# A change to a kernel

A Trainium2 kernel in raw Bass. Each change is traced through the code before it is run; then its result is given, and at the end why.

## The inputs

From the reference program:

~~~python
kernel_name = 'mk_decoder_postln_d1_seqx_r8_197fe4'
~~~

The reference program's inputs, by name, type and shape:

~~~text
x: float32 [16, 56, 256]
ctx_1024: float32 [16, 1500, 128]
L0_attn_Wq: float32 [16, 256, 16]
L0_attn_bq: float32 [16, 16]
L0_attn_Wk: float32 [16, 256, 16]
L0_attn_bk: float32 [16, 16]
L0_attn_Wv: float32 [16, 256, 16]
L0_attn_bv: float32 [16, 16]
L0_attn_Wo: float32 [256, 256]
L0_attn_bo: float32 [256]
L0_xattn_Wq: float32 [256, 2048]
L0_xattn_Wk: float32 [128, 2048]
L0_xattn_Wv: float32 [128, 2048]
L0_xattn_Wo: float32 [2048, 256]
L0_xattn_gq: float32 [128]
L0_xattn_gk: float32 [128]
L0_ffn_proj1: float32 [1024, 256]
L0_ffn_proj1_bias: float32 [1024]
L0_ffn_proj2: float32 [256, 1024]
L0_ffn_proj2_bias: float32 [256]
L0_ffn_gate_w: float32 [256, 8]
~~~

## The kernel

This version passes the check below. Parts that the changes do not touch are left out, as marked.

~~~python
import concourse.bass as bass
from concourse import mybir
from contextlib import ExitStack
F32 = mybir.dt.float32
F32R = mybir.dt.float32r
ALU = mybir.AluOpType
ACT = mybir.ActivationFunctionType
AX = mybir.AxisListType
B, T, E = 16, 56, 256
C, SK = 128, 1500
NH, HD = 16, 16
XH, XD = 16, 128
FF = 1024
P = 128
TOK = B * T
NT = TOK // P
EC = E // P
KT = 12
KP = SK // KT
UH = 8
UW = UH * T
LN_EPS = 1e-5
RMS_EPS = 1e-5
bass_max = bass.bass_isa.ReduceOp.max
TABLES = "natural_log_exp_and_others"
def overlay(nc, name, shape, dt=F32):
    with nc.sbuf_tensor(name, shape, dt) as t:
        return t
def rsqrt_refine(dve, link, y, a, t, gain=1.0):
    link(dve.tensor_tensor(t, y, y, ALU.mult))
    link(dve.tensor_tensor(t, t, a, ALU.mult))
    link(dve.tensor_scalar(t, t, -0.5, 1.5, ALU.mult, ALU.add))
    return dve.scalar_tensor_tensor(y, y, gain, t, ALU.mult, ALU.mult)
def linker(dve, sem):
    n = [0]
    def link(ins):
        n[0] += 1
        ins.then_inc(sem, 1)
        dve.wait_ge(sem, n[0])
    return link
def self_attention(nc, a, ident, gains, x_nat, xT, x1T_hi, x1T_lo, qo, wk_parts, xq_lo, vo_stored):
    ctx = ExitStack()
    with ctx:
        def sb(name, shape, dt=F32):
            return ctx.enter_context(nc.sbuf_tensor(name, shape, dt))
        def sem(name):
            return ctx.enter_context(nc.semaphore(name))
        PAIRS = B // 2
        NP = 4
# ... lines 50 to 59 left out
        vbd = sb("sa_vbd", [P, B, NH // 2, 2 * HD])
# ... lines 61 to 72 left out
        ps = ctx.enter_context(nc.psum_tensor("sa_ps", [P, 8, 512], F32))
# ... lines 74 to 79 left out
        WQ_PART = EC * XH * XD // PAIRS
# ... lines 81 to 83 left out
        WARM = 3
        VO_BESIDE = {5: (0, 1), 6: (2, 3)}
        OUT_BESIDE = {6: (0, 1), 7: (2, 3)}
        warm_set, k_loaded = sem("sa_warm_set"), sem("sa_k_loaded")
        cleared, xb_ready = sem("sa_cleared"), sem("sa_xb_ready")
        qT_mm, kT_mm, v_mm, qT_ready, kT_ready, v_low, v_high = (
            sem("sa_qT_mm"), sem("sa_kT_mm"), sem("sa_v_mm"), sem("sa_qT_ready"), sem("sa_kT_ready"),
# ... lines 91 to 101 left out
        GROUPS = (0, 4), (4, NT)
# ... lines 103 to 124 left out
        def _(pool):
            pool.memset(qT[:, :, TOK:TOK + 8], 0.0).then_inc(cleared, 1)
            pool.memset(vbd[:, :, :, :], 0.0).then_inc(cleared, 1)
            pool.memset(probs[:, :, :, :], 0.0).then_inc(cleared, 1)
            def shift(p):
                pr = probs[:, p % NP, :, 0:T]
                pool.wait_ge(max_ready, p + 1)
                pool.tensor_tensor(pr, pr, rmax[:, p % NP, :].unsqueeze(2).broadcast_to([P, NH, T]),
                                   ALU.subtract).then_inc(shifted, 1)
            def norm(p):
                pr = probs[:, p % NP, :, 0:T]
                pool.wait_ge(sum_ready, p + 1)
                pool.tensor_tensor(pr, pr, rsum[:, p % 2, :].unsqueeze(2).broadcast_to([P, NH, T]),
                                   ALU.mult).then_inc(normed, 1)
            for p in range(3):
                shift(p)
            norm(0)
            for p in range(PAIRS):
                if p + 1 < PAIRS:
                    norm(p + 1)
                if p + 3 < PAIRS:
                    shift(p + 3)
                if p == 5:
                    pool.wait_ge(x_loaded, 32)
# ... lines 149 to 152 left out
        def _(act):
# ... lines 154 to 160 left out
            for m in range(4):
                i, n = divmod(m, 2)
                act.wait_ge(qT_mm, m + 1)
                act.activation(qT[:, i, n * UW:(n + 1) * UW], ps[:, m, 0:UW], ACT.Identity,
                               bias=bias[:, 0, i:i + 1]).then_inc(qT_ready, 1)
            def take_v(m):
                act.wait_ge(v_mm, m + 1)
                if m == 0:
                    act.wait_ge(cleared, 2)
                act.activation(vbd[0:T, 4 * m:4 * m + 4, :, 0:HD],
                               ps[0:T, m, :].rearrange("p (b g d) -> p b g d", b=4, d=HD),
                               ACT.Copy).then_inc(v_low, 1)
            def exp(p):
                pr = probs[:, p % NP, :, 0:T]
                act.wait_ge(shifted, p + 1)
                act.activation(pr, pr, ACT.Exp).then_inc(exped, 1)
            def take_pT(p):
                act.wait_ge(pT_mm, p + 1)
                if p >= 2:
                    act.wait_ge(y_mm, p - 1)
                act.activation(pT[:, p % 2, :, :], ps[:, 0:2, :].rearrange("p k (g q) -> p (k g) q", q=P),
                               ACT.Copy).then_inc(pT_ready, 1)
            def take_y(p):
                act.wait_ge(y_mm, p + 1)
                for i in range(EC):
                    act.activation(yT[:, i, 2 * p * T:2 * (p + 1) * T], ps[:, 2 + p % 2, i * 128:i * 128 + 2 * T],
                                   ACT.Identity, bias=bias[:, 2, i:i + 1]).then_inc(yT_ready, 1)
            def take_vo(m):
                act.wait_ge(vo_mm, m + 1)
                act.activation(vo[:, m * 2 * E:(m + 1) * 2 * E], ps[:, 6 + m % 2, :], ACT.Copy).then_inc(vo_ready, 1)
            def table(g):
                tiles = slice(*GROUPS[g])
                act.wait_ge(ln_table, g + 1)
                act.activation(lnl[:, tiles], lna[:, tiles], ACT.Ln).then_inc(ln_log, 1)
                act.wait_ge(ln_log, g + 1)
                act.activation(lny[:, tiles], lnl[:, tiles], ACT.Exp, scale=-0.5).then_inc(ln_est, 1)
            def x1T_high(n):
                act.wait_ge(x1T_mm, n + 1)
                act.activation(x1T_hi[:, :, n * P:(n + 1) * P],
                               ps[:, n % 4, 0:EC * P].rearrange("p (k t) -> p k t", k=EC),
                               ACT.Copy).then_inc(hi_ready, 1)
            for m in range(4):
                take_v(m)
                if m < 3:
                    exp(m)
# ... lines 206 to 225 left out
            take_vo(6)
            take_vo(7)
            for n in range(*GROUPS[1]):
                x1T_high(n)
        @block.vector
        def _(dve):
            link = linker(dve, dve_chain)
            dve.memset(pT[:, 0, 0:4, :], 0.0).then_inc(warm_set, 1)
            dve.wait_ge(bias_loaded, 48)
            for m in range(4):
                i, n = divmod(m, 2)
                dve.wait_ge(kT_mm, m + 1)
                for par in range(2):
                    dve.tensor_scalar(kT2[:, i, par, n * UW:(n + 1) * UW], ps[:, 4 + m, 0:UW],
                                      bias[:, 1, i:i + 1], parity[:, par:par + 1],
                                      ALU.add, ALU.mult).then_inc(kT_ready, 1)
            def take_v(m):
                dve.wait_ge(v_mm, m + 1)
                dve.tensor_copy(vbd[64:64 + T, 4 * m:4 * m + 4, :, HD:2 * HD],
                                ps[64:64 + T, m, :].rearrange("p (b g d) -> p b g d", b=4, d=HD)
                                ).then_inc(v_high, 1)
            def head_rows(p):
                dve.wait_ge(s_mm, p + 1)
                if p == 0:
                    dve.wait_ge(cleared, 3)
                if p >= NP:
                    dve.wait_ge(pT_mm, p - NP + 1)
                for i in range(EC):
                    for o in range(2):
                        col = 2 * T * i + T * o
                        dve.scalar_tensor_tensor(
                            probs[:, p % NP, 8 * i + o:8 * i + 8:2, 0:T], ps[:, 4:8, col:col + T], HD ** -0.5,
                            causal[:, :].unsqueeze(1).broadcast_to([P, 4, T]), ALU.mult, ALU.add
                        ).then_inc(s_masked, 1)
                dve.wait_ge(s_masked, 4 * (p + 1))
                dve.tensor_reduce(rmax[:, p % NP, :], probs[:, p % NP, :, 0:T], AX.X, ALU.max).then_inc(max_ready, 1)
            def row_sums(p):
                dve.wait_ge(exped, p + 1)
                if p >= 2:
                    dve.wait_ge(normed, p - 1)
                link(dve.tensor_reduce(rsum[:, p % 2, :], probs[:, p % NP, :, 0:T], AX.X, ALU.add))
                dve.reciprocal(rsum[:, p % 2, :], rsum[:, p % 2, :]).then_inc(sum_ready, 1)
            def stats(n):
                dve.wait_ge(o_mm, n + 1)
                dve.wait_ge(xb_ready, n + 1)
                link(dve.tensor_tensor(z[:, n, :], ps[:, 4 + n % 2, 0:E], z[:, n, :], ALU.add))
                link(dve.bn_stats(stat[:, n, :], z[:, n, :]))
                dve.bn_aggr(mv[:, n, :], stat[:, n, :]).then_inc(stat_ready, 1)
            def variances(g):
                tiles = slice(*GROUPS[g])
                dve.wait_ge(stat_ready, tiles.stop)
                dve.tensor_scalar(lna[:, tiles], mv[:, tiles, 1], LN_EPS, None, ALU.add).then_inc(ln_table, 1)
            def normalise(g):
                tiles = slice(*GROUPS[g])
                dve.wait_ge(ln_table, g + 1)
                dve.wait_ge(ln_est, g + 1)
                link(rsqrt_refine(dve, link, lny[:, tiles], lna[:, tiles], lnt[:, tiles]))
                for n in range(*GROUPS[g]):
                    dve.tensor_scalar(z[:, n, :], z[:, n, :], mv[:, n, 0:1], lny[:, n:n + 1],
                                      ALU.subtract, ALU.mult).then_inc(x1_ready, 1)
            def x1T_low(n):
                dve.wait_ge(hi_ready, n + 1)
                dve.tensor_tensor(x1T_lo[:, :, n * P:(n + 1) * P],
                                  ps[:, n % 4, 0:EC * P].rearrange("p (k t) -> p k t", k=EC),
                                  x1T_hi[:, :, n * P:(n + 1) * P].bitcast(F32), ALU.subtract).then_inc(lo_ready, 1)
            for p in range(3):
                head_rows(p)
                take_v(p)
            row_sums(0)
            take_v(3)
            for p in range(PAIRS):
                if p + 1 < PAIRS:
                    row_sums(p + 1)
                if p + 3 < PAIRS:
                    head_rows(p + 3)
                if p >= 1:
                    part = slice((p - 1) * WQ_PART, p * WQ_PART)
                    dve.wait_ge(xq_hi_ready, p)
                    dve.tensor_tensor(xq_lo[:, part], xwq[:, part], xq_hi[:, part].bitcast(F32), ALU.subtract
                                      ).then_inc(xq_lo_ready, 1)
                for n in OUT_BESIDE.get(p, ()):
                    stats(n)
            variances(0)
            stats(4)
            normalise(0)
            stats(5)
# ... lines 312 to 323 left out
        def _(pe):
# ... lines 325 to 328 left out
            for w, base, done in ((wq, 0, qT_mm), (wk, 4, kT_mm)):
                if w is wk:
                    pe.wait_ge(k_loaded, 16)
                for m in range(4):
# ... lines 333 to 336 left out
                    mm.then_inc(done, 1)
            def project_v(m):
                if m == 0:
                    pe.wait_ge(v_loaded, 16)
                pe.wait_ge(qT_ready, m + 1)
                for b in range(4 * m, 4 * m + 4):
                    for par in range(2):
                        for k in range(EC):
                            mm = pe.matmul(ps[64 * par:64 * par + T, m, (b % 4) * P:(b % 4 + 1) * P],
                                           xT[:, k, b * T:(b + 1) * T],
                                           wv[:, k, :].rearrange("p (g q d) -> p q g d", q=2, d=HD)[:, par],
                                           start=(k == 0), stop=(k == EC - 1))
                mm.then_inc(v_mm, 1)
            def scores(p):
                if p >= 1:
                    pe.wait_ge(s_masked, 4 * p)
                else:
                    pe.wait_ge(kT_ready, 8)
                    pe.wait_ge(qT_ready, 4)
                    pe.wait_ge(cleared, 1)
                for e in range(2):
                    b = 2 * p + e
                    for i in range(EC):
                        for r in range(4):
                            rows = slice(32 * r, 32 * r + 32)
                            col = 2 * T * i
                            mm = pe.matmul(ps[64 * e:64 * e + 64, 4 + r, col:col + 2 * T],
                                           qT[rows, i, b * T:b * T + 64], kT2[rows, i, :, b * T:(b + 1) * T],
                                           start=True, stop=True)
                mm.then_inc(s_mm, 1)
            def turn(p):
                pe.wait_ge(normed, p + 1)
                if p >= 1:
                    pe.wait_ge(pT_ready, p)
                else:
                    pe.wait_ge(v_low, 4)
                    pe.wait_ge(v_high, 4)
                    pe.wait_ge(ident_loaded, 32)
                for g in range(NH // 2):
                    mm = pe.transpose(ps[:, g // 4, (g % 4) * P:(g % 4 + 1) * P],
                                      probs[:, p % NP, 2 * g:2 * g + 2, :], ident[:, :])
                mm.then_inc(pT_mm, 1)
            def weigh(p):
                pe.wait_ge(pT_ready, p + 1)
                if p >= 2:
                    pe.wait_ge(yT_ready, 2 * (p - 1))
                for e in range(2):
                    for g in range(NH // 2):
                        r = 32 * (g % 4)
                        mm = pe.matmul(ps[r:r + 32, 2 + p % 2, (g // 4) * P + e * T:(g // 4) * P + (e + 1) * T],
                                       vbd[:, 2 * p + e, g, :], pT[:, p % 2, g, 64 * e:64 * e + T],
                                       start=True, stop=True)
                mm.then_inc(y_mm, 1)
            def project_out(n):
                if n == 0:
                    pe.wait_ge(o_loaded, 16)
                    pe.wait_ge(s_masked, 4 * PAIRS)
                pe.wait_ge(yT_ready, 2 * ((n * P + P - 1) // (2 * T) + 1))
                if n >= 2:
                    pe.wait_ge(stat_ready, n - 1)
                for k in range(EC):
                    mm = pe.matmul(ps[:, 4 + n % 2, 0:E], yT[:, k, n * P:(n + 1) * P], wo[:, k, :],
                                   start=(k == 0), stop=(k == EC - 1))
                mm.then_inc(o_mm, 1)
            def project_vo(m):
                if m == 0:
                    pe.wait_ge(xvo_loaded, 32)
                    pe.wait_ge(s_masked, 4 * PAIRS)
                if m >= 2:
                    pe.wait_ge(vo_ready, m - 1)
                for h in (2 * m, 2 * m + 1):
                    mm = pe.matmul(ps[:, 6 + m % 2, (h % 2) * E:(h % 2 + 1) * E], xwvT[:, h, :], xwo[:, h, :],
                                   start=True, stop=True)
                mm.then_inc(vo_mm, 1)
            def turn_x1(n):
                pe.wait_ge(x1_ready, n + 1)
                if n == 0:
                    pe.wait_ge(yT_ready, 2 * PAIRS)
                if n >= 4:
                    pe.wait_ge(lo_ready, n - 3)
                for k in range(EC):
                    mm = pe.transpose(ps[:, n % 4, k * P:(k + 1) * P], z[:, n, k * P:(k + 1) * P], ident[:, :])
                mm.then_inc(x1T_mm, 1)
            for p in range(3):
                scores(p)
                project_v(p)
            project_v(3)
            for p in range(PAIRS):
                if p + 3 < PAIRS:
                    scores(p + 3)
                turn(p)
                if p >= 1:
                    weigh(p - 1)
                for n in OUT_BESIDE.get(p, ()):
                    project_out(n)
                for m in VO_BESIDE.get(p, ()):
                    project_vo(m)
            weigh(PAIRS - 1)
            for n in range(4, NT):
                project_out(n)
            project_vo(4)
            project_vo(5)
            for n in range(*GROUPS[0]):
                turn_x1(n)
# ... lines 441 to 444 left out
def query_path(nc, a, ident, gains, x1T_hi, x1T_lo, qo, wk_parts, xq_lo, wk_in, ctxT_in, wk_loaded, ctxT_loaded,
               x_nat, vo_stored):
    ctx = ExitStack()
    with ctx:
        def sb(name, shape, dt=F32):
            return ctx.enter_context(nc.sbuf_tensor(name, shape, dt))
        def sem(name):
            return ctx.enter_context(nc.semaphore(name))
        QH = 4
# ... lines 454 to 464 left out
        ps = ctx.enter_context(nc.psum_tensor("xq_ps", [P, 8, 512], F32))
# ... lines 466 to 473 left out
        V = (XH // QH) * NT
        TURN_LAG, QP_LAG = 2, 3
        @block.sync
        def _(sp):
            for i in range(XH // QH):
                heads = slice(i * QH, (i + 1) * QH)
                sp.dma_start(wkT[:, heads, :], a.xk_wT.rearrange("(h d) c -> d h c", d=XD)[:, heads, :]
                             ).then_inc(wkT_loaded[i], 16)
            sp.dma_start(a.x1.rearrange("(n p) e -> p n e", p=P), x_nat[:, :, :]).then_inc(x1_stored, 16)
            sp.dma_start(wk_in, a.xk_w).then_inc(wk_loaded, 16)
            for b in range(2):
                sp.dma_start(ctxT_in[:, b, :, :].rearrange("c t p -> c (t p)"), a.ctxT[b]
                             ).then_inc(ctxT_loaded[b], 16)
            sp.wait_ge(x1_stored, 16)
            sp.wait_ge(vo_stored, 32)
        @block.tensor
        def _(pe):
            def project(v):
                n, quarter = divmod(v, XH // QH)
                if v >= 4:
                    pe.wait_ge(qn_ready, v - 3)
                out, rows, cols = ps[:, v % 4, :], slice(n * P, (n + 1) * P), slice(quarter * 512, (quarter + 1) * 512)
                for k in range(EC):
                    pe.matmul(out, x1T_hi[:, k, rows], wq_hi[:, k, cols], start=(k == 0), stop=False)
                    pe.matmul(out, x1T_hi[:, k, rows], wq_lo[:, k, cols], start=False, stop=False)
                    mm = pe.matmul(out, x1T_lo[:, k, rows], wq_hi[:, k, cols], start=False, stop=(k == EC - 1))
                mm.then_inc(q_mm, 1)
            def turn(v):
                pe.wait_ge(qn_ready, v + 1)
                if v >= 2:
                    pe.wait_ge(qhT_ready, v - 1)
                for g in range(QH):
                    mm = pe.transpose(ps[:, 4 + v % 2, g * P:(g + 1) * P], qn[:, v % 4, g, :], ident[:, :])
                mm.then_inc(qT_mm, 1)
            def project_to_ctx(v):
                if v < XH // QH:
                    pe.wait_ge(wkT_loaded[v], 16)
                pe.wait_ge(qhT_ready, v + 1)
                if v >= 2:
                    pe.wait_ge(qp_ready, v - 1)
                for g in range(QH):
                    mm = pe.matmul(ps[:, 6 + v % 2, g * P:(g + 1) * P], wkT[:, QH * (v % (XH // QH)) + g, :],
                                   qhT[:, v % 2, g, :], start=True, stop=True)
                mm.then_inc(qp_mm, 1)
# ... lines 518 to 572 left out
class Phase:
    def __init__(self, b=None, pair=None, i=0):
        self.b, self.pair, self.i = b, pair, i
    def shift(self, n):
        return Phase(self.b + n) if self.pair is None else Phase(None, self.pair, self.i + n)
    def at(self, per_phase, const):
        if self.pair is None:
            return per_phase * self.b + const
        return self.pair * (2 * per_phase) + (per_phase * self.i + const)
    def parity(self):
        return (self.i if self.b is None else self.b) % 2
    def within(self, first, last):
        return self.b is None or first <= self.b <= last
    def tokens(self):
        start = self.at(T, 0)
        return slice(start, start + T) if self.pair is None else bass.ds(start, T)
def each_phase(eng, body, loop_end):
    for b in (-1, 0, 1):
        body(Phase(b))
    with eng.Fori(1, loop_end // 2) as pair:
        for i in range(2):
            body(Phase(None, pair, i))
    for b in range(loop_end, B + 1):
        body(Phase(b))
def wait(eng, s, value):
    if not isinstance(value, int) or value > 0:
        eng.wait_ge(s, value)
STEPS = 2 * KT
SHIFT_LAG = KT + 2
DEN_LAG = SHIFT_LAG + 1
PV_LAG = SHIFT_LAG + 3
TD = 5
NPR = 6
EARLY = 2
WH = 6
def pos_s(ph, j):
    h, t = divmod(j, KT)
    if ph.b is not None:
        u = 2 * ph.b + h
        return KT * u + t + (u - 2 + (t > TD) if u >= 2 else 0)
    return ph.at(2 * (KT + 1), (KT + 1) * h + t - 2 + (t > TD))
def pos_d(ph, h):
    if ph.b is not None:
        u = 2 * ph.b + h
        return min(KT * u + TD + 1, STEPS * B) + u - 2
    return ph.at(2 * (KT + 1), (KT + 1) * h + TD - 1)
def bank_s(ph, j):
    h, t = divmod(j, KT)
    return pos_s(ph, j) % 2 if ph.b is not None else (h + t + (t > TD)) % 2
def bank_d(ph, h):
    return pos_d(ph, h) % 2 if ph.b is not None else (h + TD + 1) % 2
def closes(ph, j):
    return j % KT == TD and (ph.b is None or 2 <= 2 * ph.b + j // KT <= 2 * B + 1)
def lagged(ph, j, lag):
    y = j - lag
    return y if ph.b is None or 0 <= STEPS * ph.b + y < STEPS * B else None
def vector_shifts(ph, y):
    return ph.b is not None and (ph.b == B - 1 and y % 4 != 3 or ph.b == B)
def vector_adds(ph, y):
    return ph.b is not None and ph.b == B and y % 2 == 1
def early_products(ph, j):
    if ph.b == B - 1 and j >= 4:
        first, last = j - 4, j - 3
    elif ph.b == B and j % 2 == 0 and j <= 16:
        first, last = STEPS - 4 + j // 2, STEPS - 3 + j // 2
    elif ph.b == B and j == 17:
        first, last = STEPS + 5, EARLY * XH
    else:
        return []
    return [divmod(i, XH) for i in range(first, last)]
def vector_heads(ph):
    return UH if ph.b == -1 else WH
def split_at(ph, j):
    if j % 4 or not ph.within(-1, 14):
        return None
    if j == 20:
        return (2, 0) if ph.within(-1, 13) else None
    return (1, j // 4 + 1)
def cross_attention(nc, a, qo, wk_parts, ctxT_in, probs, wk_in, wk_loaded, ctxT_loaded, vo, vo_loaded,
                    early_ps):
    ctx = ExitStack()
    with ctx:
        def sb(name, shape, dt=F32):
            return ctx.enter_context(nc.sbuf_tensor(name, shape, dt))
        def sem(name):
            return ctx.enter_context(nc.semaphore(name))
# ... lines 659 to 678 left out
        k_ps = ctx.enter_context(nc.psum_tensor("xa_k_ps", [P, 2, 2, 512], F32))
        s_ps = ctx.enter_context(nc.psum_tensor("xa_s_ps", [P, 2, 512], F32))
        o_ps = ctx.enter_context(nc.psum_tensor("xa_o_ps", [P, 2, 512], F32))
        def score_slot(j):
            return scores[0:KP, j % STEPS, :, :].rearrange("p h q -> p (h q)")
        def squares(ph, j):
            if ph.b == -1:
                return scores[0:KP, KT + 4 * (j % 2):KT + 4 * (j % 2) + 3, :, :].rearrange("p s h q -> p (s h q)")[:, 0:UH * XD]
            return sq[:, j % 2, :]
# ... lines 688 to 704 left out
        def add_den(eng, ph, y):
            hy = (y // KT) % 2
            wait(eng, exp_done, ph.at(STEPS, y + 1))
            if y % KT == 1:
                closing = ph if y > 0 else ph.shift(-1)
                if closing.b is None or 2 * closing.b + hy >= 2:
                    wait(eng, s_done, pos_d(closing, hy) + 1)
# ... lines 712 to 718 left out
        def _(sp):
            def load_ctxT(ph):
                src = a.ctxT[ph.b] if ph.b is not None else a.ctxT[bass.ds(ph.at(1, 0), 1)].rearrange("o c k -> (o c) k")
                sp.dma_start(ctxT_in[:, ph.parity(), :, :].rearrange("c t p -> c (t p)"), src
                             ).then_inc(ctxT_loaded[ph.parity()], 16)
            def load_nat(ph):
                src = a.ctx[ph.b].rearrange("(p t) c -> p (t c)", t=KT) if ph.b is not None else \
                    a.ctx[bass.ds(ph.at(1, 0), 1)].rearrange("o (p t) c -> (o p) (t c)", t=KT)
                sp.dma_start(ctx_nat[:, ph.parity(), :, :].rearrange("p t c -> p (t c)"), src
                             ).then_inc(nat_loaded[ph.parity()], 16)
            def body(ph):
                if ph.within(-1, 14):
                    wait(sp, pv_done, ph.at(STEPS, 0))
                    load_nat(ph.shift(1))
                if ph.within(-1, 12):
                    wait(sp, hi_ready, ph.at(KT // 2, KT))
                    wait(sp, lo_ready, ph.at(KT // 2, KT))
                    load_ctxT(ph.shift(3))
                if ph.b == B - 1:
                    sp.wait_ge(k_done, STEPS * B)
                    sp.dma_start(vo[:, :, :], a.vo).then_inc(vo_loaded, 16)
            each_phase(sp, body, 12)
        @block.gpsimd
        def _(pool):
            pool.memset(ones[:, :], 1.0).then_inc(ones_set, 1)
            pool.wait_ge(ones_set, 1)
            def q_low(ph, h):
                pool.wait_ge(qhi_ready, ph.at(2, h + 1))
                pool.tensor_tensor(q_lo[:, h, :, :], qo[:, UH * h:UH * h + UH, ph.tokens()],
                                   q_hi[:, h, :, :].bitcast(F32), ALU.subtract).then_inc(qlo_ready, 1)
            def body(ph):
                if ph.b == -1:
                    q_low(Phase(0), 0)
                    return
                for j in range(STEPS):
                    h, t = divmod(j, KT)
                    y = lagged(ph, j, SHIFT_LAG)
                    if y is not None and not vector_shifts(ph, y):
                        if y % KT == 0:
                            pool.wait_ge(gmax_ready, ph.at(2, y // KT + 1))
                        if ph.b == B - 1:
                            pool.wait_ge(shift_done, ph.at(STEPS, y))
                        wait(pool, exp_done, ph.at(STEPS, y - 1))
                        pool.tensor_tensor(shifted[:, y % 2, :], score_slot(y), gmax[:, (y // KT) % 2, :],
                                           ALU.subtract).then_inc(shift_done, 1)
                    y = lagged(ph, j, DEN_LAG)
                    if y is not None and y % KT and not vector_adds(ph, y):
                        add_den(pool, ph, y)
                    if ph.within(0, 15) and t == KT - 1:
                        wait(pool, max_done, ph.at(2 * (KT - 1), (KT - 1) * (h + 1)))
                        wait(pool, shift_done, ph.at(STEPS, KT * (h - 1)))
                        pool.tensor_tensor(spare[:, :], ones[:, 0:1], ones[:, 1:2], ALU.mult)
                        pool.partition_all_reduce(gmax[:, h, :], cmax[:, h, :], KP, bass_max
                                                  ).then_inc(gmax_ready, 1)
                    if t == 6 and ph.within(0, 15) and not (ph.b == 15 and h == 1):
                        q_low(ph.shift(h), 1 - h)
            each_phase(pool, body, 14)
        @block.scalar
        def _(act):
            def q_high(ph, h):
                act.activation(q_hi[:, h, :, :], qo[:, UH * h:UH * h + UH, ph.tokens()], ACT.Copy
                               ).then_inc(qhi_ready, 1)
            def split_high(ph, c):
                i = ph.parity()
                act.wait_ge(ctxT_loaded[i], 16 * (ph.b // 2 + 1) if ph.b is not None else
                            ph.pair * 16 + 16 * (ph.i // 2 + 1))
                if ph.within(2, B):
                    act.wait_ge(s_done, pos_s(ph.shift(-2), KT + 2 * c + 1) + 1)
                act.activation(ctxT_hi[:, i, 2 * c:2 * c + 2, :], ctxT_in[:, i, 2 * c:2 * c + 2, :],
                               ACT.Copy).then_inc(hi_ready, 1)
            def body(ph):
                for j in range(STEPS):
                    h, t = divmod(j, KT)
                    if ph.within(-1, 14):
                        wait(act, k_done, ph.at(STEPS, STEPS + j + 1))
                        wait(act, summed, ph.at(STEPS, STEPS + j - 1))
                        k_cols = k_ps[0:KP, j % 2, :, :].rearrange("p k n -> p (k n)")
                        for g in range(vector_heads(ph), UH):
                            head = UH * (j % 2) + g
                            own = k_cols[:, g * XD:(g + 1) * XD]
                            act.activation(own, own, ACT.Square,
                                           accum_out=ss[:, j // 2, head:head + 1])
                        act.activation(squares(ph, j), k_cols[:, 0:vector_heads(ph) * XD], ACT.Square
                                       ).then_inc(squared, 1)
                    if split_at(ph, j):
                        ahead, c = split_at(ph, j)
                        split_high(ph.shift(ahead), c)
                    if closes(ph, j):
                        n = ph.at(2, h - 1)
                        act.wait_ge(s_done, pos_d(ph, h) + 1)
                        wait(act, o_taken, ph.at(2, h - 2))
                        act.activation(lden[:, :], s_ps[:, bank_d(ph, h), 0:UW], ACT.Ln).then_inc(den_ln, 1)
                        act.wait_ge(den_ln, n)
                        act.activation(rden[:, :], lden[:, :], ACT.Exp, scale=-1.0).then_inc(den_table, 1)
                    y = lagged(ph, j, SHIFT_LAG)
                    if y is not None:
                        wait(act, shift_done, ph.at(STEPS, y + 1))
                        wait(act, pv_done, ph.at(STEPS, y - NPR + 1))
                        wait(act, den_done, ph.at(STEPS, y - NPR + 1))
                        act.activation(probs[0:KP, y % NPR, :], shifted[:, y % 2, :], ACT.Exp).then_inc(exp_done, 1)
                    for step, ahead, g in ((13, 1, slice(0, 6)), (1, 0, slice(6, 12))):
                        if j == step and ph.shift(ahead).within(0, 15):
                            n = ph.at(2, 3 if ahead else 2)
                            act.wait_ge(mean_ready, n)
                            act.activation(lg[:, g, :], ss[:, g, :], ACT.Ln).then_inc(ln_ready, 1)
                            act.wait_ge(ln_ready, n)
                            act.activation(rk[:, ph.shift(ahead).parity(), g, :], lg[:, g, :], ACT.Exp, scale=-0.5
                                           ).then_inc(table_ready, 1)
                    if t == 4 and ph.within(0, 15) and not (ph.b == 15 and h == 1):
                        if h == 1:
                            act.wait_ge(s_done, pos_s(ph, KT - 1) + 1)
                        elif ph.b != 0:
                            act.wait_ge(s_done, pos_s(ph.shift(-1), STEPS - 1) + 1)
                        q_high(ph.shift(h), 1 - h)
            act.wait_ge(wk_loaded, 16)
            split_high(Phase(0), 0)
            for c in range(4):
                part = slice(c * 512, (c + 1) * 512)
# ... lines 837 to 840 left out
        def _(dve):
            def split_low(ph, c):
                i = ph.parity()
                dve.wait_ge(hi_ready, ph.at(KT // 2, c + 1))
                dve.tensor_tensor(ctxT_lo[:, i, 2 * c:2 * c + 2, :], ctxT_in[:, i, 2 * c:2 * c + 2, :],
                                  ctxT_hi[:, i, 2 * c:2 * c + 2, :].bitcast(F32), ALU.subtract).then_inc(lo_ready, 1)
            def body(ph):
                for j in range(STEPS):
                    h, t = divmod(j, KT)
                    if ph.within(0, 15):
# ... lines 851 to 854 left out
                        dve.tensor_tensor(scores[0:KP, j, :, :],
                                          s_ps[0:KP, bank_s(ph, j), 0:UW].rearrange("p (g q) -> p g q", q=T),
                                          rk[:, ph.parity(), t, UH * h:UH * h + UH].unsqueeze(2)
                                          .broadcast_to([KP, UH, T]), ALU.mult).then_inc(s_taken, 1)
                    if (ph.within(-1, 14) and j >= 1) or (ph.within(0, 15) and j == 0):
                        i = (j - 1) % STEPS
                        of = ph if j >= 1 else ph.shift(-1)
                        dve.wait_ge(squared, ph.at(STEPS, STEPS + j))
                        dve.tensor_reduce(ss[:, i // 2, UH * (i % 2):UH * (i % 2) + vector_heads(of)],
                                          squares(of, i).rearrange("p (g d) -> p g d", d=XD), AX.X, ALU.add
                                          ).then_inc(summed, 1)
                    if ph.within(0, 15) and t >= 1:
                        dve.wait_ge(s_taken, pos_s(ph, j) + 1)
                        if t == 1:
# ... lines 869 to 871 left out
                        else:
                            wait(dve, max_done, ph.at(2 * (KT - 1), (KT - 1) * h + t - 1))
                            dve.tensor_tensor(cmax[:, h, :], score_slot(j), cmax[:, h, :], ALU.max
                                              ).then_inc(max_done, 1)
                    for step, ahead, g in ((13, 1, slice(0, 6)), (1, 0, slice(6, 12))):
                        if not ph.shift(ahead).within(0, 15):
                            continue
                        n = 3 if ahead else 2
                        if j == step:
                            dve.wait_ge(summed, ph.at(STEPS, STEPS + KT if ahead else STEPS))
                            dve.tensor_scalar(ss[:, g, :], ss[:, g, :], 1.0 / XD, RMS_EPS, ALU.mult, ALU.add
                                              ).then_inc(mean_ready, 1)
                        if j == step + 1:
                            dve.wait_ge(table_ready, ph.at(2, n))
                            count = [0]
                            def link(ins):
                                count[0] += 1
                                ins.then_inc(newton, 1)
                                dve.wait_ge(newton, ph.at(6, 3 * (n - 1) + count[0]))
                            rsqrt_refine(dve, link, rk[:, ph.shift(ahead).parity(), g, :], ss[:, g, :], nt[:, g, :],
                                         XD ** -0.5).then_inc(rk_ready, 1)
                    y = lagged(ph, j, SHIFT_LAG)
                    if y is not None and vector_shifts(ph, y):
                        if y % KT == 0:
                            dve.wait_ge(gmax_ready, ph.at(2, y // KT + 1))
# ... lines 897 to 900 left out
                    y = lagged(ph, j, DEN_LAG)
                    if y is not None and y % KT and vector_adds(ph, y):
                        add_den(dve, ph, y)
                    if closes(ph, j):
# ... lines 905 to 911 left out
                        dve.wait_ge(pv_done, ph.at(STEPS, KT * (h - 1)))
                        dve.scalar_tensor_tensor(qo[:, UH * h:UH * h + UH, ph.shift(-1).tokens()],
                                                 o_ps[:, h, 0:UW].rearrange("p (g q) -> p g q", q=T), -1.0,
                                                 rden[:, :].rearrange("p (g q) -> p g q", q=T), ALU.mult, ALU.mult
                                                 ).then_inc(o_taken, 1)
                    if split_at(ph, j):
                        ahead, c = split_at(ph, j)
                        split_low(ph.shift(ahead), c)
            dve.wait_ge(wk_loaded, 16)
            split_low(Phase(0), 0)
# ... lines 922 to 928 left out
        def _(pe):
            def three(out, l_hi, l_lo, r_hi, r_lo):
                pe.matmul(out, l_hi, r_hi, start=True, stop=False)
                pe.matmul(out, l_hi, r_lo, start=False, stop=False)
                return pe.matmul(out, l_lo, r_hi, start=False, stop=True)
            def project_k(ph, j, c):
                if ph.b == -1 and j < 2:
                    pe.wait_ge(wk_lo_ready, 2 * j + c + 1)
                i, t, cols = ph.shift(1).parity(), j // 2, slice((2 * (j % 2) + c) * 512, (2 * (j % 2) + c + 1) * 512)
                return three(k_ps[0:KP, j % 2, c, :], ctxT_hi[:, i, t, :], ctxT_lo[:, i, t, :],
                             wk_hi[:, cols], wk_lo[:, cols])
            def body(ph):
                for j in range(STEPS):
                    h, t = divmod(j, KT)
                    if ph.within(-1, 14):
                        if j % 4 == 0:
                            pe.wait_ge(hi_ready, ph.at(KT // 2, KT // 2 + j // 4 + 1))
                            pe.wait_ge(lo_ready, ph.at(KT // 2, KT // 2 + j // 4 + 1))
                        wait(pe, squared, ph.at(STEPS, STEPS + j - 1))
                        project_k(ph, j, 0)
                    if ph.within(0, 15):
                        if t == 0:
                            pe.wait_ge(qhi_ready, ph.at(2, h + 1))
                            pe.wait_ge(qlo_ready, ph.at(2, h + 1))
                        wait(pe, s_taken, pos_s(ph, j) - 1)
                        i = ph.parity()
                        three(s_ps[0:KP, bank_s(ph, j), 0:UW], ctxT_hi[:, i, t, :], ctxT_lo[:, i, t, :],
                              q_hi[:, h, :, :].rearrange("p g q -> p (g q)"),
                              q_lo[:, h, :, :].rearrange("p g q -> p (g q)")).then_inc(s_done, 1)
                    if closes(ph, j):
                        pe.wait_ge(den_done, ph.at(STEPS, KT * (h - 1)))
                        wait(pe, s_taken, pos_d(ph, h) - 1)
                        pe.matmul(s_ps[:, bank_d(ph, h), 0:UW], ones[:, :], den[:, h, :], start=True, stop=True
                                  ).then_inc(s_done, 1)
                    if ph.within(-1, 14):
                        project_k(ph, j, 1).then_inc(k_done, 1)
                    y = lagged(ph, j, PV_LAG)
                    if y is not None:
                        ty, hy, of = y % KT, (y // KT) % 2, ph.shift(y // STEPS)
                        if ty == 0:
                            wait(pe, o_taken, ph.at(2, y // KT - 1))
                            if hy == 0:
                                pe.wait_ge(nat_loaded[of.parity()], 16 * (of.b // 2 + 1) if of.b is not None else
                                           of.pair * 16 + 16 * (of.i // 2 + 1))
                        wait(pe, exp_done, ph.at(STEPS, y + 1))
                        pe.matmul(o_ps[:, hy, 0:UW], ctx_nat[:, of.parity(), ty, :], probs[0:KP, y % NPR, :],
                                  start=(ty == 0), stop=(ty == KT - 1)).then_inc(pv_done, 1)
                    for n, head in early_products(ph, j):
                        if n == 0 and head == 0:
                            pe.wait_ge(vo_loaded, 16)
                            pe.wait_ge(squared, STEPS * B)
                        pe.matmul(early_ps[:, n, 0:E], qo[:, head, n * P:(n + 1) * P], vo[:, head, :],
                                  start=(head == 0), stop=(head == XH - 1))
            pe.wait_ge(ones_set, 1)
            each_phase(pe, body, 14)
def output_and_mlp(nc, a, qo, hT_hi, hT_lo, vo, vo_lo, early_ps):
    ctx = ExitStack()
    with ctx:
        def sb(name, shape, dt=F32):
            return ctx.enter_context(nc.sbuf_tensor(name, shape, dt))
        def sem(name):
            return ctx.enter_context(nc.semaphore(name))
        FC = FF // P
        NHB = 4
# ... lines 993 to 1016 left out
        ps = ctx.enter_context(nc.psum_tensor("om_ps", [P, 8, 512], F32))
# ... lines 1018 to 1029 left out
        GROUPS = ((0, 4), (4, 7)), ((0, 4), (4, 6), (6, 7))
        TURN_BEFORE = 3
        HALF_TILES = (4, NT)
        block = ctx.enter_context(nc.Block())
        def turn_bank(n):
            return n if n < 4 else (0, 1, 7)[n - 4]
        @block.sync
        def _(sp):
            sp.dma_start(x1[:, :, :], a.x1.rearrange("(n p) e -> p n e", p=P)).then_inc(x1_loaded, 16)
            sp.dma_start(ident[:, :], a.ident).then_inc(x1_loaded, 16)
            sp.dma_start(w1[:, :, :], a.w1T.rearrange("(k p) f -> p k f", p=P)).then_inc(w_loaded, 16)
            sp.dma_start(w2[:, :, :], a.w2T.rearrange("(k p) e -> p k e", p=P)).then_inc(w_loaded, 16)
            sp.dma_start(b1[:, :], a.b1).then_inc(b_loaded, 16)
            sp.dma_start(b2[:, :], a.b2.partition_broadcast(P)).then_inc(b_loaded, 16)
            for n in range(NT):
                sp.wait_ge(out_ready, n + 1)
                sp.dma_start(a.out[n * P:(n + 1) * P, :], z[:, n, :]).then_inc(stored, 16)
            sp.wait_ge(stored, 16 * NT)
        def q_pieces(n):
            heads = UH if n > EARLY else UH // 2
            out = []
            for piece in range(XH // heads):
                h = piece * heads
                m, g = (2 * n + h // UH) % 4, slice(h % UH, h % UH + heads)
                out.append((q_hi[:, m, g, :], q_lo[:, m, g, :], qo[:, h:h + heads, n * P:(n + 1) * P], piece))
            return out
        def q_piece_count(n, h):
            return 2 * (n - EARLY) + 3 + h // UH if n > EARLY else h // (UH // 2) + 1
        def vo_low(eng, c):
            eng.wait_ge(vo_hi_ready, c + 1)
            eng.tensor_tensor(vo_lo[:, 2 * c:2 * c + 2, :], vo[:, 2 * c:2 * c + 2, :],
                              vo_hi[:, 2 * c:2 * c + 2, :].bitcast(F32), ALU.subtract).then_inc(vo_lo_ready[c % 2], 1)
        @block.gpsimd
        def _(pool):
            for c in range(1, XH // 2, 2):
                vo_low(pool, c)
            for i, (w, hi, lo) in enumerate(((w1, w1_hi, w1_lo), (w2, w2_hi, w2_lo))):
                pool.wait_ge(w_hi_ready, i + 1)
                pool.tensor_tensor(lo[:, :, :], w[:, :, :], hi[:, :, :].bitcast(F32), ALU.subtract).then_inc(w_lo_ready, 1)
            pool.wait_ge(b_loaded, 32)
            for n in range(NT):
                pool.wait_ge(x2_ready, n + 1)
                pool.tensor_tensor(xb[:, n, :], z[:, n, :], b2[:, :], ALU.add).then_inc(xb_ready, 1)
        @block.scalar
        def _(act):
            def q_high(n):
                for hi, _, src, piece in q_pieces(n):
                    if n >= EARLY + 2:
                        act.wait_ge(z_mm, n - EARLY - 1)
                    act.activation(hi, src, ACT.Copy).then_inc(q_hi_ready, 1)
                    if n == EARLY:
                        for c in (2 * piece, 2 * piece + 1):
                            act.activation(vo_hi[:, 2 * c:2 * c + 2, :], vo[:, 2 * c:2 * c + 2, :],
                                           ACT.Copy).then_inc(vo_hi_ready, 1)
            def table(i, g, count):
                tiles = slice(*GROUPS[i][g])
                act.wait_ge(ln_a, count)
                act.activation(lnl[:, i, tiles], lna[:, i, tiles], ACT.Ln).then_inc(ln_l, 1)
                act.wait_ge(ln_l, count)
                act.activation(lny[:, i, tiles], lnl[:, i, tiles], ACT.Exp, scale=-0.5).then_inc(ln_y, 1)
            def x2T_high(n):
                act.wait_ge(x2T_mm, n + 1)
                act.activation(x2T_hi[:, :, n * P:(n + 1) * P],
                               ps[:, turn_bank(n), 0:EC * P].rearrange("p (k t) -> p k t", k=EC),
                               ACT.Copy).then_inc(x2T_hi_ready, 1)
            for n in range(EARLY, NT):
                q_high(n)
                if n in (EARLY + 2, EARLY + 3):
                    act.wait_ge(w_loaded, 32)
                    w, hi = ((w1, w1_hi), (w2, w2_hi))[n - EARLY - 2]
                    act.activation(hi[:, :, :], w[:, :, :], ACT.Copy).then_inc(w_hi_ready, 1)
            table(0, 0, 1)
# ... lines 1102 to 1126 left out
        def _(dve):
            link = linker(dve, dve_chain)
            def q_low(n):
                for hi, lo, src, piece in q_pieces(n):
                    dve.wait_ge(q_hi_ready, q_piece_count(n, 0) + piece)
                    dve.tensor_tensor(lo, src, hi.bitcast(F32), ALU.subtract).then_inc(q_lo_ready, 1)
                    if n == EARLY:
                        vo_low(dve, 2 * piece)
            def stats(i, n, sums, other):
                link(dve.tensor_tensor(z[:, n, :], sums, other[:, n, :], ALU.add))
                link(dve.bn_stats(stat[:, n, :], z[:, n, :]))
                dve.bn_aggr(mv[:, n, :], stat[:, n, :]).then_inc(stat_ready, 1)
            def variances(i, g, count):
                tiles = slice(*GROUPS[i][g])
                dve.wait_ge(stat_ready, NT * i + tiles.stop)
                dve.tensor_scalar(lna[:, i, tiles], mv[:, tiles, 1], LN_EPS, None, ALU.add).then_inc(ln_a, 1)
            def normalise(i, g, count):
                tiles = slice(*GROUPS[i][g])
                dve.wait_ge(ln_a, count)
                dve.wait_ge(ln_y, count)
                link(rsqrt_refine(dve, link, lny[:, i, tiles], lna[:, i, tiles], lnt[:, i, tiles]))
                for n in range(*GROUPS[i][g]):
                    dve.tensor_scalar(z[:, n, :], z[:, n, :], mv[:, n, 0:1], lny[:, i, n:n + 1],
                                      ALU.subtract, ALU.mult).then_inc(out_ready if i else x2_ready, 1)
            def x2T_low(n):
                dve.wait_ge(x2T_hi_ready, n + 1)
                dve.tensor_tensor(x2T_lo[:, :, n * P:(n + 1) * P],
                                  ps[:, turn_bank(n), 0:EC * P].rearrange("p (k t) -> p k t", k=EC),
                                  x2T_hi[:, :, n * P:(n + 1) * P].bitcast(F32), ALU.subtract).then_inc(x2T_lo_ready, 1)
            q_low(EARLY)
            q_low(EARLY + 1)
            dve.wait_ge(x1_loaded, 32)
            for n in range(EARLY):
                stats(0, n, early_ps[:, n, 0:E], x1)
            for n in range(EARLY, NT):
                if n + 2 < NT:
                    q_low(n + 2)
                dve.wait_ge(z_mm, n - EARLY + 1)
                stats(0, n, ps[:, 4 + n % 4, 0:E], x1)
                if n == 3:
# ... lines 1167 to 1195 left out
        def _(pe):
            def three(out, l_hi, l_lo, r_hi, r_lo, first, last):
                pe.matmul(out, l_hi, r_hi, start=first, stop=False)
                pe.matmul(out, l_hi, r_lo, start=False, stop=False)
                return pe.matmul(out, l_lo, r_hi, start=False, stop=last)
            def project_out(n):
                if n >= EARLY + 4:
                    pe.wait_ge(stat_ready, n - 3)
                for h in range(XH):
# ... lines 1205 to 1213 left out
            def turn(n):
                pe.wait_ge(x2_ready, n + 1)
                if n == 4:
                    pe.wait_ge(x2T_lo_ready, 2)
                for k in range(EC):
                    mm = pe.transpose(ps[:, turn_bank(n), k * P:(k + 1) * P], z[:, n, k * P:(k + 1) * P], ident[:, :])
                mm.then_inc(x2T_mm, 1)
# ... lines 1221 to 1257 left out
def program(nc, a):
    with nc.psum_tensor("early_ps", [P, EARLY, 512], F32) as early_ps:
        pass
    with ExitStack() as outer:
        vo_loaded = outer.enter_context(nc.semaphore("vo_loaded"))
        with ExitStack() as ctx:
            qo = ctx.enter_context(nc.sbuf_tensor("qo", [P, XH, TOK], F32))
            vo = overlay(nc, "vo", [P, XH, E])
            wk_parts = ctx.enter_context(nc.sbuf_tensor("wk_parts", [P, 2, XH * XD], F32R))
            ctxT_in = ctx.enter_context(nc.sbuf_tensor("ctxT_in", [P, 2, KT, KP], F32))
            probs = ctx.enter_context(nc.sbuf_tensor("probs", [P, NPR, UW], F32))
            wk_in = probs[:, :, :].rearrange("p n q -> p (n q)")[:, 0:XH * XD]
            wk_loaded = ctx.enter_context(nc.semaphore("wk_loaded"))
            ctxT_loaded = [ctx.enter_context(nc.semaphore(f"ctxT_loaded{i}")) for i in range(2)]
            vo_stored = ctx.enter_context(nc.semaphore("vo_stored"))
            xT = overlay(nc, "xT", [P, EC, TOK])
            with nc.sbuf_tensor("x1T_lo", [P, EC, TOK], F32R) as x1T_lo, \
                    nc.sbuf_tensor("x1T_hi", [P, EC, TOK], F32R) as x1T_hi, \
                    nc.sbuf_tensor("xq_lo", [P, EC * XH * XD], F32R) as xq_lo, \
                    nc.sbuf_tensor("x_nat", [P, NT, E], F32) as x_nat, \
                    nc.sbuf_tensor("ident", [P, P], F32) as ident, nc.sbuf_tensor("gains", [P, 2], F32) as gains:
# ... lines 1279 to 1283 left out
        hT_hi = outer.enter_context(nc.sbuf_tensor("hT_hi", [P, FF // P, TOK], F32R))
        hT_lo = outer.enter_context(nc.sbuf_tensor("hT_lo", [P, FF // P, TOK], F32R))
        vo_lo = outer.enter_context(nc.sbuf_tensor("vo_lo", [P, XH, E], F32R))
        output_and_mlp(nc, a, qo, hT_hi, hT_lo, vo, vo_lo, early_ps)
def kernel(**inputs):
# ... lines 1289 to 1292 left out
    def heads_in(w):
        return w.transpose(1, 0, 2).reshape(E, NH * HD)
    def columns(v):
        return v.reshape(-1, P).T
# ... lines 1297 to 1320 left out
    for name, v in host.items():
        v = np.ascontiguousarray(v)
        arrays["in_" + name] = v
        a.__dict__[name] = nc.dram_tensor("in_" + name, v.shape, mybir.dt.from_np(v.dtype), kind="ExternalInput").ap()
    a.out = nc.dram_tensor("out", (TOK, E), F32, kind="ExternalOutput").ap()
    a.x1 = nc.dram_tensor("x1_scratch", (TOK, E), F32, kind="Internal").ap()
    a.vo = nc.dram_tensor("vo_scratch", (P, XH, E), F32, kind="Internal").ap()
# ... lines 1328 to 1331 left out
~~~

## The check

Each version is built for the chip and then run in the instruction-level simulator with its race detector on. The run must end, and the outputs must be finite and agree with the reference within bounds. A version can fail by a data race, a semaphore race, a deadlock, NaN or inf, wrong values, a read of memory that it has not written, or a refusal by the build. The simulator fills memory that was never written with NaN and refuses most reads of bytes that still belong to an earlier tile.

## Change 1, to the kernel above

~~~diff
--- before.py
+++ after.py
@@ -241,6 +241,8 @@
                                       ALU.add, ALU.mult).then_inc(kT_ready, 1)
             def take_v(m):
                 dve.wait_ge(v_mm, m + 1)
+                if m == 0:
+                    dve.wait_ge(cleared, 2)
                 dve.tensor_copy(vbd[64:64 + T, 4 * m:4 * m + 4, :, HD:2 * HD],
                                 ps[64:64 + T, m, :].rearrange("p (b g d) -> p b g d", b=4, d=HD)
                                 ).then_inc(v_high, 1)
@@ -289,8 +291,8 @@
                                   ps[:, n % 4, 0:EC * P].rearrange("p (k t) -> p k t", k=EC),
                                   x1T_hi[:, :, n * P:(n + 1) * P].bitcast(F32), ALU.subtract).then_inc(lo_ready, 1)
             for p in range(3):
+                take_v(p)
                 head_rows(p)
-                take_v(p)
             row_sums(0)
             take_v(3)
             for p in range(PAIRS):
@@ -418,8 +420,8 @@
                     mm = pe.transpose(ps[:, n % 4, k * P:(k + 1) * P], z[:, n, k * P:(k + 1) * P], ident[:, :])
                 mm.then_inc(x1T_mm, 1)
             for p in range(3):
+                project_v(p)
                 scores(p)
-                project_v(p)
             project_v(3)
             for p in range(PAIRS):
                 if p + 3 < PAIRS:
@@ -603,7 +605,7 @@
 PV_LAG = SHIFT_LAG + 3
 TD = 5
 NPR = 6
-EARLY = 2
+EARLY = 3
 WH = 6
 def pos_s(ph, j):
     h, t = divmod(j, KT)
@@ -633,10 +635,10 @@
 def early_products(ph, j):
     if ph.b == B - 1 and j >= 4:
         first, last = j - 4, j - 3
-    elif ph.b == B and j % 2 == 0 and j <= 16:
-        first, last = STEPS - 4 + j // 2, STEPS - 3 + j // 2
+    elif ph.b == B and j <= 16:
+        first, last = STEPS - 4 + j, STEPS - 3 + j
     elif ph.b == B and j == 17:
-        first, last = STEPS + 5, EARLY * XH
+        first, last = STEPS + 13, EARLY * XH
     else:
         return []
     return [divmod(i, XH) for i in range(first, last)]
@@ -789,6 +791,9 @@
             def body(ph):
                 for j in range(STEPS):
                     h, t = divmod(j, KT)
+                    if split_at(ph, j):
+                        ahead, c = split_at(ph, j)
+                        split_high(ph.shift(ahead), c)
                     if ph.within(-1, 14):
                         wait(act, k_done, ph.at(STEPS, STEPS + j + 1))
                         wait(act, summed, ph.at(STEPS, STEPS + j - 1))
@@ -800,9 +805,6 @@
                                            accum_out=ss[:, j // 2, head:head + 1])
                         act.activation(squares(ph, j), k_cols[:, 0:vector_heads(ph) * XD], ACT.Square
                                        ).then_inc(squared, 1)
-                    if split_at(ph, j):
-                        ahead, c = split_at(ph, j)
-                        split_high(ph.shift(ahead), c)
                     if closes(ph, j):
                         n = ph.at(2, h - 1)
                         act.wait_ge(s_done, pos_d(ph, h) + 1)
~~~

### Trace

1. The diff, in order.
 - DVE `take_v(0)` gains `dve.wait_ge(cleared, 2)`; buffer `vbd`.
 - DVE runs `take_v(p)` before `head_rows(p)`; `v_high`, `s_masked`.
 - PE runs `project_v(p)` before `scores(p)`; banks 0-3 and 4-7.
 - `EARLY` goes 2 to 3: `early_ps` is three banks, and the tile split in `output_and_mlp` moves.
 - `early_products` runs at every j up to 16 of phase 16, with a tail from STEPS + 13.
 - ACT `split_high` moves ahead of the squares; `ctxT_hi`, `hi_ready`.

2. Does DVE still write `vbd` after the Pool memset? Formerly `cleared` 3 in `head_rows(0)` came first. Now `take_v(0)` waits for 2. Pool increments in the order qT, vbd, probs, and the memset of `vbd` is the second. ACT uses the same value. `head_rows(0)` keeps its wait for 3 before touching `probs`. Closed.

3. Can the new PE/DVE order cycle? PE: v0 (qT_ready 1), s0 (kT_ready 8, qT_ready 4, cleared 1), v1, s1 (s_masked 4), v2, s2 (s_masked 8), v3. DVE: eight kT writes, take_v(0) (v_mm 1), head_rows(0) (s_mm 1), take_v(1) (v_mm 2), head_rows(1), take_v(2), head_rows(2). Each wait names an item earlier on the other queue. ACT gives qT_ready 1 to 4 before any `take_v`; its exp(0) depends on max_ready 1 through Pool, which does not need ACT's later copies. No cycle.

4. PSUM there: project_v(m) writes bank m after `qT_ready` m+1, so ACT has read it. scores(0) writes banks 4-7 after kT_ready 8. ACT reads partitions 0-55 of bank m and DVE reads 64-119, which are different quadrants; the Trainium skill's PSUM page states that different quadrants of one bank do not collide.

5. Does a third `early_ps` bank hit live data? It is opened and released first in `program`, so it covers banks 0-2; `k_ps` takes four banks, 0-3, then `s_ps` 4-5 and `o_ps` 6-7. Bank 2 is `k_ps[:, 1, 0]`, last used at phase 14, j=23. The first product waits `squared, STEPS * B` = 384. Squares are counted over phases -1..14, 16*24 = 384, and the count at j=23 comes after its per-head activations on ACT's FIFO. The last read of banks 2-3 is therefore covered.

6. Product indices: phase 15, j=4..23 gives 0..19; phase 16, j=0..16 gives 20+j = 20..36; j=17 gives 37..47. All 48 appear once, in order, with start at 0, 16, 32 and stop at 15, 31, 47. Each n has its own bank, so a start does not clear another open group.

7. Is `qo` final for n=2? Tokens 256-383 belong to batches 4-6, overwritten by phase 8. PE in phase 15 has waited `o_taken` near 30, beyond them. `vo` is waited for once, at index 0.

8. `output_and_mlp` with 3. Pieces: n=3 gives four, counts 1-4; n=4 gives 5,6; n=5 gives 7,8; n=6 gives 9,10, matching `2 * (n - EARLY) + 3`. Slots m: 2,3 / 0,1 / 2,3 / 0,1. Reuse at n=5 waits z_mm 1 (tile 3), at n=6 z_mm 2 (tile 4). The weights split at n=5 and 6 with indices 0 and 1; both are inside range(3, 7).

9. Does losing the wait at `n >= EARLY + 4` (now 7, never met) expose a bank? Tiles 3..6 use banks 7,4,5,6, all distinct. Bank 6 no longer carries tile 2. `turn_bank(2)` rewrites bank 2 only after x2_ready 3, behind DVE's stats of tiles 0-3. DVE: q_low(3), q_low(4), stats 0-2, then n=3 does q_low(5), n=4 does q_low(6); tile 3 still falls inside the loop for `if n == 3`. The rest of `project_out` and the PE issue loop are left out and stay undecided.

10. `split_high` earlier: can it wait on work that needs ACT's current square? Phase ph, j=0: target ph+1, c=1, needs pos_s(ph-1, 15). ACT has already passed k_done for (ph-1, 23), and PE issues that score before it. j=16 needs (ph-1, 23), likewise passed. j=20 needs (ph, 13) after k_done for (ph, 19). Phase -1 targets 0 and 1, with no s_done wait. `ctxT_loaded` for ph+2 comes from SP at ph-1, which waits hi_ready and lo_ready 6ph+6, reached at j=16 of ph-1. No cycle.

11. Are `ctxT_hi` readers protected? The s_done wait remains inside `split_high` and covers both halves of score tiles 2c and 2c+1. `split_low` follows hi_ready with unchanged counts.

12. Nothing printed fails. The riskiest new access is the early matmul into bank 2 over `k_ps`, closed by `pe.wait_ge(squared, STEPS * B)`. What remains is the hidden use of EARLY; the forecast is a pass.

Verdict before the run: it passes the check (chance of passing: 88 in 100).

### Result

The version passed the check.

## Why change 1 passed

A near version failed with a data race:

~~~text
RaceCondition: Single-core race (core 0)
WRITE(sa_vbd) without proper synchronization with prior op WRITE(sa_vbd) which is Pool instruction #6, but this WRITE is only synchronized with Pool instructions through #4.
Prior Instruction I-71 :  PL Memset out=[dt.float32@sa_vbd_set:[[4096, 128], [1, 4096]]] mode=Const constant=0  update:S[sa_cleared]++1
Current Instruction I-265 : DVE TensorCopy wait:S[sa_v_mm]>=1 out=[dt.float32@sa_vbd_set+262160:[[4096, 56], [32, 32], [1, 16]]] in=[dt.float32@sa_ps_set+262144:[[4096, 56], [1, 512]]]  update:S[sa_v_high]++1
~~~

From that version to this one:

~~~diff
--- before.py
+++ after.py
@@ -242,4 +242,6 @@
             def take_v(m):
                 dve.wait_ge(v_mm, m + 1)
+                if m == 0:
+                    dve.wait_ge(cleared, 2)
                 dve.tensor_copy(vbd[64:64 + T, 4 * m:4 * m + 4, :, HD:2 * HD],
                                 ps[64:64 + T, m, :].rearrange("p (b g d) -> p b g d", b=4, d=HD)
~~~

The reordering put `take_v(0)`, the first DVE access to `vbd` in both orders, ahead of `head_rows(0)`. In the original kernel `head_rows(0)` ran before it, so `dve.wait_ge(cleared, 3)` also protected the later copy. With `take_v(p)` first, that wait comes too late.

The added `if m == 0:` with `dve.wait_ge(cleared, 2)` restores the order. Pool issues three memsets that increment `cleared`: `qT`, `vbd`, `probs`. The value 2 takes in the one on `vbd`.

The near version lacks only those two lines. Its message names the pair: I-71, the Pool Memset of `sa_vbd` that increments `sa_cleared`, and I-265, the DVE TensorCopy that waits only for `sa_v_mm` at 1. The copy's offset 262160 is 64 * 4096 + 16, which is `vbd[64:64 + T, ...]` at column `HD`. The matmul behind `v_mm` takes no wait for the second clear, since `project_v(0)` waits for `v_loaded` and `qT_ready`, so nothing orders the two writes.

The deciding rule is in the message: a write must be synchronized with another engine's earlier write to the same bytes. The skill's overview agrees that engines are ordered only by semaphores. In the near version on a chip (not run), a late memset would erase V values.

The trace in hindsight. The forecast was right. Step 2 decided it: it found that the old protection was `cleared` 3 in `head_rows(0)` and that the new wait for 2 covers the memset of `vbd`. The near run fails exactly without that wait.

Recounted: products 0..19, 20..36 and 37..47 make 48; `squared` reaches 24 * 16 = 384; the q piece counts are 1-4, 5-6, 7-8, 9-10; output tiles 3..6 use banks 7, 4, 5, 6.

Step 9 left part of `project_out` and the PE issue loop open, and the pass settles that doubt for the simulator. Step 12 named the bank 2 matmul as riskiest; the near run exposes the `vbd` copy, already closed in step 2.

To carry over. When two calls on one engine swap places, list the waits that the first gave the second for free, and check that each buffer cleared by another engine is still waited for before its new first write.
